# Two modulated layers: gated recurrence, causal attention and token-shift feed-forward blocks

A Trainium2 kernel in raw Bass, and a series of changes to it. Each change is traced through the code, then its result is given.

Eight items go through a software pipeline: `iterations` walks 40 slots per trip and, in each slot, calls `stage` for up to five items, item `i + 1 - n` at time `PERIOD * n + slot`. Each engine runs its own `stage` in that order, and the `T_` constants say at which time a step of an item is issued. SP moves inputs and reloads, Pool does layer-norm scaling and residual sums, the Scalar engine activations and copies out of PSUM, the Tensor engine matmuls and transposes, and the Vector engine statistics, scan, maxima and normalisation. Most buffers are single or two halves chosen by `q`, so an item's data are overwritten by a later item. Between engines only counted semaphores keep those reuses in order.

## The inputs

The reference program's inputs, by name, type and shape:

~~~text
L0_attn_x: float32 [8, 512, 128]
L0_attn_w_norm: float32 [128]
L0_attn_W_in: float32 [128, 96]
L0_attn_b_in: float32 [96]
L0_attn_W_x: float32 [32, 32]
L0_attn_b_x: float32 [32]
L0_attn_W_dt: float32 [32, 32]
L0_attn_b_dt: float32 [32]
L0_attn_W_out: float32 [32, 128]
L0_attn_b_out: float32 [128]
L0_ffn_W_r: float32 [128, 128]
L0_ffn_W_k: float32 [128, 128]
L0_ffn_W_v: float32 [128, 128]
L0_ffn_mu_r: float32 [128]
L0_ffn_mu_k: float32 [128]
L0_c: float32 [8, 128]
L0_wmod: float32 [128, 768]
L1_attn_Wq: float32 [128, 128]
L1_attn_Wk: float32 [128, 128]
L1_attn_Wv: float32 [128, 128]
L1_attn_Wo: float32 [128, 128]
L1_attn_bo: float32 [128]
L1_attn_denom_bias: float32 [1, 16, 1, 1]
L1_ffn_W_r: float32 [128, 128]
L1_ffn_W_k: float32 [128, 128]
L1_ffn_W_v: float32 [128, 128]
L1_ffn_mu_r: float32 [128]
L1_ffn_mu_k: float32 [128]
L1_c: float32 [8, 128]
L1_wmod: float32 [128, 768]
~~~

## The kernel

This version passes the check below. Parts that the changes do not touch are left out, as marked.

~~~python
from contextlib import ExitStack
import concourse.bass as bass
from concourse import mybir
ALU = mybir.AluOpType
ACT = mybir.ActivationFunctionType
AX_X = mybir.AxisListType.X
F32 = mybir.dt.float32
BF16 = mybir.dt.bfloat16
NB = 8
L = 512
D = 128
P = 128
NT = L // P
S = 32
H = 16
HD = D // H
HG = 4
NG = H // HG
NU = 10
HALF = 64
PARTS = 3
NS = PARTS * (PARTS + 1) // 2
KA = NS * HD
KB = KA + PARTS
NEG = -1.0e30
LOWEST = -3.0e38
LN_EPS = 1e-5
RMS_EPS = 1e-8
LOADS = 2 * (PARTS + 1)
READS = (1, 2, 3, 4, 6, 8, 10, 12, 14, 16)
NR = READS[-1]
WEIGH = ((0, 0, 256), (0, 256, 512), (1, 128, 320), (1, 320, 512), (2, 256, 512), (3, 384, 512))
PERIOD = NG * NU
DEPTH = 5
T_LOAD = 0
# ... lines 36 to 38 left out
T_MOD = 22
T_H = 25
T_SQ = 29
T_SUM = 33
T_RMS = 40
T_XH = 42
T_HN = 43
T_GATE0 = 44
T_UZG = 45
T_UDT = 48
T_SCAN = 50
# ... lines 50 to 61 left out
T_STD2 = 73
T_HAT2 = 74
T_HC1 = 76
T_Q = 78
T_K = 80
T_REST_Q = 80
T_REST_K = 85
T_PART2_Q = 82
T_PART2_K = 86
T_PART3_Q = 86
T_PART3_K = 87
T_V = 86
T_STORE = 88
T_STACK = 92
T_GATE1 = 101
T_ROW = 98
T_MAX = T_ROW + NU
T_COL = T_ROW + 2 * NU
T_PV = T_COL + NU + 1
T_TURN = T_PV + len(WEIGH)
T_LOAD_GB = T_TURN + NU * (NG - 1)
T_OC = T_TURN + NU * (NG - 1) + 8
T_X3 = T_OC + 7
T_LN3 = T_X3 + 1
T_STD3 = T_X3 + 3
T_GATE2 = T_X3 + 4
T_HAT3 = T_X3 + 5
T_HC2 = T_X3 + 7
T_DIFF1 = T_X3 + 8
T_MIX1 = T_X3 + 10
T_R1 = T_X3 + 12
T_K1 = T_X3 + 15
T_KV1 = T_X3 + 18
T_OUT = T_X3 + 19
assert T_OUT < PERIOD * DEPTH
def build(nc, x, w_in, w_norm, b_in, w_x, b_x, w_dt, b_dt, w_out, b_out, f0, c0T, wmod0,
          wqT, wkT, wvT, woT, bo, denom_bias, f1, c1T, wmod1, out):
    ctx = ExitStack()
    with ctx:
        def sb(name, shape, dt=F32):
            return ctx.enter_context(nc.sbuf_tensor(name, shape, dt))
        def bank(name):
            return ctx.enter_context(nc.psum_tensor(name, [P, 512], F32))
        mod_dram = nc.dram_tensor("mod_rows", (NB, 6 * D), F32).ap()
        q_dram = nc.dram_tensor("q_parts", (2, PARTS, HD, H, L), BF16).ap()
        k_dram = nc.dram_tensor("k_parts", (2, NS, HD, H, L), BF16).ap()
# ... lines 108 to 125 left out
        wk_sb = sb("wk_sb", [P, D])
        wv_sb = sb("wv_sb", [P, D])
        wo_sb = sb("wo_sb", [P, D])
        bo_sb = sb("bo_sb", [P, D])
        exp_bias = sb("exp_bias", [P, H])
        ffn_w = sb("ffn_w", [P, 2, 3, D])
        ffn_mu = sb("ffn_mu", [P, 2, 2])
        mod = sb("mod", [P, 2, 5, D])
        gb1 = sb("gb1", [P, D])
        x_in = sb("x_in", [P, 2, NT, D])
        stats = [sb(f"stats{n}", [P, NT, 6]) for n in range(4)]
        mean_var = [sb(f"mean_var{n}", [P, NT, 2]) for n in range(4)]
        var_eps = [sb(f"var_eps{n}", [P, NT]) for n in range(4)]
        rstd = [sb(f"rstd{n}", [P, NT]) for n in range(4)]
        x_hat = [sb(f"x_hat{n}", [P, NT, D]) for n in range(4)]
        h_tok = sb("h_tok", [P, NT, D])
        h_sq = sb("h_sq", [P, NT, D])
        h_sum = sb("h_sum", [P, NT])
        h_mean = sb("h_mean", [P, NT])
        h_rms = sb("h_rms", [P, NT])
        h_norm = h_sq
        hn_ch = sb("hn_ch", [P, L])
        w_out_g = sb("w_out_g", [S + 1, D])
        g_tanh = sb("g_tanh", [S, L])
        uz = sb("uz", [2 * S, L])
        u_tanh = sb("u_tanh", [S, L])
        dt_tanh = sb("dt_tanh", [S, L])
        keep = sb("keep", [S, L])
        feed = sb("feed", [S, L])
        state = sb("state", [S, L])
        y = sb("y", [S + 1, L])
        gate_raw, gate_sign, gate_abs, gate_size = (t[0:NB, :].rearrange("b (k c) -> b k c", k=4)
                                                    for t in (keep, feed, state, u_tanh))
        x1 = sb("x1", [P, NT, D])
        x2 = sb("x2", [P, NT, D])
        x_bo = sb("x_bo", [P, 2, NT, D])
        g_bo = sb("g_bo", [P, D])
        x3 = sb("x3", [P, NT, D])
        x4 = sb("x4", [P, NT, D])
        wo_g = sb("wo_g", [P, 2, D])
        wv_g0 = sb("wv_g0", [P, D])
        wv_g1 = sb("wv_g1", [P, D])
        h_ch = [sb(f"h_ch{n}", [P, 1 + L]) for n in range(3)]
        h_diff = [x_hat[1][:, :, :].rearrange("p t c -> p (t c)"), x_hat[3][:, :, :].rearrange("p t c -> p (t c)")]
        mix_k = h_diff
        ffn_out = [sb(f"ffn_out{n}", [P, NT, D]) for n in range(2)]
# ... lines 172 to 183 left out
        max_rows = sb("max_rows", [HG * PARTS * NT, 2, P], BF16)
        probs = sb("probs", [P, 2, NU, 512])
        o_heads = sb("o_heads", [P, L])
        denom = sb("denom", [P, NT, HG])
# ... lines 188 to 192 left out
        pv_bank = bank("pv_bank")
        front = bank("front")
        end = bank("end")
        turn = bank("turn")
# ... lines 197 to 201 left out
        ln2_stat ln2_mv ln2_rs ln2_hat ln3_stat ln3_mv ln3_rs ln3_hat
        h_scaled h_done h_sq_done h_sum_done rms_step hn_done gh_done xh_done wog_done wg0_done
        hn_ps hn_copied uzg_ps uz_done g_done udt_ps ut_done dt_done
        scan_step y_done out_ps x1_done
        hc0_ps hc0_done diff0_done mix0_done r0_ps r0_done k0_ps k0_done ksq0_done kv0_ps kv0_done x2_done
        hc1_ps hc1_done q_ps q_full k_ps k_full v_ps v_done
# ... lines 208 to 210 left out
        col_ready exp_done pv_done o_copied turn_ready denom_step o_norm
        oc_ps oc_done wo_ps x3_done
        hc2_ps hc2_done diff1_done mix1_done r1_ps r1_done k1_ps k1_done ksq1_done kv1_ps kv1_done
        x4_done out_stored waited""".split()
        s = {name: ctx.enter_context(nc.semaphore(name)) for name in names}
        def floor0(count):
            return max(count, 0) if isinstance(count, int) else count
        def stand_alone(eng, count):
            if not isinstance(count, int):
                eng.sem_inc(s["waited"], 1)
        def over(t):
            return t.unsqueeze(1).broadcast_to([t.shape[0], NT, t.shape[1]])
        def along(t):
            return t.unsqueeze(2).broadcast_to([P, NT, D])
        def tiles(t):
            return t.rearrange("p (t c) -> p t c", t=NT)
        def group_at(T, start):
            if 0 <= T - start < PERIOD:
                return (T - start) // NU, (T - start) % NU
            return None, None
        def iterations(eng, stage):
            def body(i, parity):
                for slot in range(PERIOD):
                    for n in range(DEPTH):
                        b = i + 1 - n
                        if not isinstance(b, int) or 0 <= b < NB:
                            stage(b, (parity + 1 - n) % 2, PERIOD * n + slot)
# ... lines 238 to 248 left out
        def _(sp):
            def load(dst, src, name):
                sp.dma_start(dst, src).then_inc(s[name], 16)
            def col(v, lo, hi):
                return v[lo:hi].rearrange("(p o) -> p o", o=1)
            def load_x(b, q):
                load(x_in[:, q], x[bass.ds(b, 1)].rearrange("o (t p) c -> p (o t) c", p=P), "x_loaded")
            sp.sem_inc(s["out_stored"], 16)
            load(c_sb[:, 0], c0T, "w_loaded")
# ... lines 258 to 266 left out
            load(w_xdt[S:2 * S, S:2 * S], w_dt, "w_loaded")
            load(b_xdt[0:S, :], col(b_x, 0, S), "w_loaded")
            load(b_xdt[S:2 * S, :], col(b_dt, 0, S), "w_loaded")
            load(w_out_sb[0:S, :], w_out, "w_loaded")
            load(w_out_sb[S:S + 1, :], b_out.rearrange("(o n) -> o n", o=1), "w_loaded")
            for dst, src in ((wq_sb, wqT), (wk_sb, wkT), (wv_sb, wvT), (wo_sb, woT)):
                load(dst[:, :], src, "w_loaded")
            load(bo_sb[:, :], bo.partition_broadcast(P), "w_loaded")
            load(exp_bias[:, :], denom_bias.rearrange("a h b c -> (a h b c)").partition_broadcast(P), "w_loaded")
            for n, f in enumerate((f0, f1)):
                for j in range(3):
                    load(ffn_w[:, n, j], f[j], "w_loaded")
                for j in range(2):
                    load(ffn_mu[:, n, j:j + 1], col(f[3 + j], 0, D), "w_loaded")
            sp.wait_ge(s["modrow_done"], 1)
            load(mod_dram.rearrange("b (k c) -> b k c", k=6), mod_row[:, :, :], "mod_stored")
            sp.wait_ge(s["mod_stored"], 16)
            sp.wait_ge(s["pool_const"], 7)
            def stage(b, q, T):
                if T == T_LOAD:
                    if not isinstance(b, int) or b > 0:
                        sp.wait_ge(s["x1_done"], floor0(b - 1))
                        stand_alone(sp, b)
                        sp.wait_ge(s["x_loaded"], 16 * b)
                        stand_alone(sp, b)
                        load_x(b, q)
                if T == T_MOD:
                    if not isinstance(b, int) or b > 0:
                        sp.wait_ge(s["mod_loaded"], 16 * b)
                        stand_alone(sp, b)
                    sp.wait_ge(s["wog1_done"], floor0(b - 1))
                    stand_alone(sp, b)
                    row = mod_dram[bass.ds(b, 1), 0:5 * D].rearrange("o n -> (o n)").partition_broadcast(P)
                    load(mod[:, q].rearrange("p k c -> p (k c)"), row, "mod_loaded")
                if T == T_LOAD_GB:
                    row = mod_dram[bass.ds(b, 1), 5 * D:].rearrange("o n -> (o n)").partition_broadcast(P)
                    load(gb1[:, :], row, "gb1_loaded")
                if T == T_STORE:
                    sp.wait_ge(s["part1_done"], 2 * (b + 1))
                    stand_alone(sp, b)
                    sp.wait_ge(s["part2_done"], 2 * (b + 1))
                    stand_alone(sp, b)
                    sp.wait_ge(s["part3_done"], 2 * (b + 1))
# ... lines 310 to 317 left out
                if T == T_STACK:
# ... lines 319 to 321 left out
                    stand_alone(sp, b)
                    sp.wait_ge(s["col_ready"], floor0(NU * NG * (b - 1)))
                    stand_alone(sp, b)
                    for half in range(2):
# ... lines 326 to 334 left out
                if k == 3:
                    G = NG * b + g
# ... lines 337 to 353 left out
        def _(pool):
# ... lines 355 to 371 left out
            def inv_std(n, b):
                pool.wait_ge(s[f"ln{n}_mv"], NT * (b + 1))
                stand_alone(pool, b)
                nc.gpsimd.tensor_scalar(var_eps[n][:, :], mean_var[n][:, :, 1], LN_EPS, None,
                                        ALU.add).then_inc(s[f"ln{n}_rs"], 1)
                pool.wait_ge(s[f"ln{n}_rs"], 2 * b + 1)
                stand_alone(pool, b)
                nc.gpsimd.tensor_tensor(rstd[n][:, :], var_eps[n][:, :], neg_half[:, :],
                                        ALU.pow).then_inc(s[f"ln{n}_rs"], 1)
            def diff(n, b):
                pool.wait_ge(s[f"hc{2 * n}_done"], b + 1)
                stand_alone(pool, b)
                nc.gpsimd.tensor_tensor(h_diff[n], h_ch[2 * n][:, 1:1 + L], h_ch[2 * n][:, 0:L],
                                        ALU.subtract).then_inc(s[f"diff{n}_done"], 1)
            def rest(n, b):
                pool.wait_ge(s["part1_done"], 2 * b + n + 1)
                stand_alone(pool, b)
                nc.gpsimd.tensor_tensor(qk_rest[:, n], qk_full[:, n], qk_part[:, n, 0],
                                        ALU.subtract).then_inc(s["rest_done"], 1)
            def last_part(n, b):
                pool.wait_ge(s["part2_done"], 2 * b + n + 1)
                stand_alone(pool, b)
                nc.gpsimd.tensor_tensor(qk_part[:, n, 2], qk_rest[:, n], qk_part[:, n, 1],
                                        ALU.subtract).then_inc(s["part3_done"], 1)
# ... lines 396 to 414 left out
            def stage(b, q, T):
                g, k = group_at(T, T_MAX)
                if k == 0:
                    max_parts(NG * b + g, g % 2)
                for n, std in enumerate((T_STD0, T_STD1, T_STD2, T_STD3)):
                    if T == std:
                        inv_std(n, b)
                if T == T_H:
# ... lines 423 to 425 left out
                    stand_alone(pool, b)
                    nc.gpsimd.tensor_tensor(x_hat[0][:, :, :], x_hat[0][:, :, :], over(mod[:, q, 1]),
                                            ALU.mult).then_inc(s["h_scaled"], 1)
                    pool.wait_ge(s["h_scaled"], b + 1)
                    stand_alone(pool, b)
                    nc.gpsimd.tensor_tensor(h_tok[:, :, :], x_hat[0][:, :, :], over(mod[:, q, 0]),
                                            ALU.add).then_inc(s["h_done"], 1)
                elif T == T_RMS:
                    pool.wait_ge(s["h_sum_done"], b + 1)
                    stand_alone(pool, b)
                    nc.gpsimd.tensor_scalar(h_mean[:, :], h_sum[:, :], 1.0 / D, RMS_EPS, ALU.mult,
                                            ALU.add).then_inc(s["rms_step"], 1)
                    pool.wait_ge(s["rms_step"], 2 * b + 1)
                    stand_alone(pool, b)
                    nc.gpsimd.tensor_tensor(h_rms[:, :], h_mean[:, :], neg_half[:, :],
                                            ALU.pow).then_inc(s["rms_step"], 1)
                    pool.wait_ge(s["rms_step"], 2 * b + 2)
                    stand_alone(pool, b)
                    nc.gpsimd.tensor_tensor(h_norm[:, :, :], h_tok[:, :, :], along(h_rms[:, :]),
                                            ALU.mult).then_inc(s["hn_done"], 1)
                elif T == T_XH:
                    nc.gpsimd.tensor_tensor(x_hat[0][:, :, :], h_tok[:, :, :], over(mod[:, q, 2]),
                                            ALU.mult).then_inc(s["gh_done"], 1)
                    pool.wait_ge(s["gh_done"], b + 1)
                    stand_alone(pool, b)
                    nc.gpsimd.tensor_tensor(x_in[:, q], x_hat[0][:, :, :], x_in[:, q],
                                            ALU.add).then_inc(s["xh_done"], 1)
                elif T == T_GATE0:
                    nc.gpsimd.tensor_tensor(w_out_g[:, :], w_out_sb[:, :], mod[0:S + 1, q, 2],
                                            ALU.mult).then_inc(s["wog_done"], 1)
                    nc.gpsimd.tensor_tensor(wv_g0[:, :], ffn_w[:, 0, 2], mod[:, q, 3],
                                            ALU.mult).then_inc(s["wg0_done"], 1)
                elif T == T_DIFF0:
                    diff(0, b)
                elif T == T_X2:
                    pool.wait_ge(s["kv0_done"], b + 1)
                    stand_alone(pool, b)
                    nc.gpsimd.tensor_tensor(x2[:, :, :], x1[:, :, :], ffn_out[0][:, :, :],
                                            ALU.add).then_inc(s["x2_done"], 1)
                if T == T_REST_Q:
                    rest(0, b)
                if T == T_REST_K:
                    rest(1, b)
                if T == T_PART3_Q:
                    last_part(0, b)
                if T == T_PART3_K:
                    last_part(1, b)
                if T == T_GATE1:
                    pool.wait_ge(s["x3_done"], floor0(b - 1))
                    stand_alone(pool, b)
                    pool.wait_ge(s["x2_done"], b + 1)
# ... lines 477 to 481 left out
                    nc.gpsimd.tensor_tensor(x_bo[:, q], x2[:, :, :], over(g_bo[:, :]),
                                            ALU.add).then_inc(s["xbo_done"], 1)
                    nc.gpsimd.tensor_tensor(wo_g[:, q], wo_sb[:, :], mod[:, q, 4],
                                            ALU.mult).then_inc(s["wog1_done"], 1)
# ... lines 486 to 492 left out
                elif T == T_OUT:
# ... lines 494 to 497 left out
                    nc.gpsimd.tensor_tensor(x4[:, :, :], x3[:, :, :], ffn_out[1][:, :, :],
                                            ALU.add).then_inc(s["x4_done"], 1)
            iterations(pool, stage)
        @block.scalar
        def _(act):
# ... lines 503 to 507 left out
            def to_channels(n, b, src):
                act.wait_ge(s[f"hc{n}_ps"], b + 1)
                nc.scalar.activation(h_ch[n][:, 1:1 + L], src[:, :], ACT.Identity,
                                     scale=mod_col[:, n, bass.ds(b, 1)],
                                     bias=mod_col[:, n + 3, bass.ds(b, 1)]).then_inc(s[f"hc{n}_done"], 1)
            def ffn_r(n, b, src):
                act.wait_ge(s[f"r{n}_ps"], b + 1)
                nc.scalar.activation(r_tanh[n][:, :], src[:, :], ACT.Tanh, scale=0.5)\
                    .then_inc(s[f"r{n}_done"], 1)
            def ffn_k(n, b, src):
                act.wait_ge(s[f"k{n}_ps"], b + 1)
                nc.scalar.activation(k_sq[n][:, :], src[:, :], ACT.Relu).then_inc(s[f"k{n}_done"], 1)
                act.wait_ge(s[f"k{n}_done"], b + 1)
                nc.scalar.activation(k_sq[n][:, :], k_sq[n][:, :], ACT.Square).then_inc(s[f"ksq{n}_done"], 1)
            def first_part(n, b):
                act.wait_ge(s[("q_full", "k_full")[n]], b + 1)
                nc.scalar.activation(qk_part[:, n, 0], qk_full[:, n], ACT.Copy).then_inc(s["part1_done"], 1)
            def second_part(n, b):
                act.wait_ge(s["rest_done"], 2 * b + n + 1)
                nc.scalar.activation(qk_part[:, n, 1], qk_rest[:, n], ACT.Copy).then_inc(s["part2_done"], 1)
            def stage(b, q, T):
                g, k = group_at(T, T_COL)
                if k is not None:
                    G = NG * b + g
                    if k == 0:
                        act.wait_ge(s["pv_done"], floor0(G - 1))
                    act.wait_ge(s["col_ready"], NU * G + k + 1)
                    nc.scalar.activation(probs[:, g % 2, k], col_bank[k % 2][:, :], ACT.Exp)\
                        .then_inc(s["exp_done"], 1)
# ... lines 537 to 539 left out
                elif T == T_HN:
                    act.wait_ge(s["hn_ps"], b + 1)
                    nc.scalar.activation(hn_ch[:, :], front[:, :], ACT.Copy).then_inc(s["hn_copied"], 1)
                elif T == T_UZG:
                    act.wait_ge(s["uzg_ps"], b + 1)
                    nc.scalar.activation(uz[:, :], front[0:2 * S, :], ACT.Identity, bias=b_uzg[0:2 * S, :])\
                        .then_inc(s["uz_done"], 1)
                    nc.scalar.activation(g_tanh[:, :], front[2 * S:3 * S, :], ACT.Tanh, scale=0.5,
                                         bias=b_uzg[2 * S:3 * S, :]).then_inc(s["g_done"], 1)
                elif T == T_UDT:
                    act.wait_ge(s["udt_ps"], b + 1)
                    nc.scalar.activation(dt_tanh[:, :], front[S:2 * S, :], ACT.Tanh, scale=0.5,
                                         bias=b_xdt[S:2 * S, :]).then_inc(s["dt_done"], 1)
                    nc.scalar.activation(u_tanh[:, :], front[0:S, :], ACT.Tanh, bias=b_xdt[0:S, :])\
                        .then_inc(s["ut_done"], 1)
                elif T == T_HC0:
                    to_channels(0, b, front)
                elif T == T_R0:
                    ffn_r(0, b, front)
                elif T == T_K0:
                    ffn_k(0, b, front)
                elif T == T_HC1:
                    to_channels(1, b, front)
                elif T == T_Q:
                    act.wait_ge(s["q_ps"], b + 1)
                    nc.scalar.activation(qk_full[:, 0], front[:, :], ACT.Copy, scale=HD ** -0.5)\
                        .then_inc(s["q_full"], 1)
                    first_part(0, b)
                elif T == T_K:
                    act.wait_ge(s["k_ps"], b + 1)
                    nc.scalar.activation(qk_full[:, 1], front[:, :], ACT.Copy).then_inc(s["k_full"], 1)
                    first_part(1, b)
                elif T == T_V:
                    act.wait_ge(s["pv_done"], floor0(NG * (b - 1)))
                    act.wait_ge(s["v_ps"], b + 1)
                    nc.scalar.activation(v_aug[:, q, :, :, 0:HD],
                                         end[:, :].rearrange("p (t h d) -> p t h d", t=NT, h=H),
                                         ACT.Copy).then_inc(s["v_done"], 1)
                elif T == T_OC:
                    act.wait_ge(s["oc_ps"], b + 1)
                    nc.scalar.activation(o_ch[:, :], end[:, :], ACT.Copy).then_inc(s["oc_done"], 1)
                elif T == T_HC2:
# ... lines 582 to 591 left out
                if k == 3:
                    G = NG * b + g
                    act.wait_ge(s["max_loaded"], floor0(16 * HG * (G - 1)))
                    act.wait_ge(s["max_ps"], G + 1)
                    nc.scalar.activation(max_rows[:, g % 2], turn_b[0:HG * PARTS * NT, 0:P],
                                         ACT.Copy).then_inc(s["max_copied"], 1)
                g, k = group_at(T, T_TURN)
                if k == 0:
                    G = NG * b + g
# ... lines 601 to 605 left out
        def _(pe):
            def turn4(src, dst, done):
                for t in range(NT):
                    mm = pe.transpose(dst[:, P * t:P * (t + 1)], src[:, t], ident[:, :])
                mm.then_inc(s[done], 1)
            def by_tile(dst, lhs, rhs, done):
                for t in range(NT):
                    mm = pe.matmul(dst[:, P * t:P * (t + 1)], lhs[:, P * t:P * (t + 1)], rhs,
                                   start=True, stop=True)
                mm.then_inc(s[done], 1)
# ... lines 616 to 628 left out
            def row_unit(b, q, g, k):
                G = NG * b + g
                read = NR * G + READS[k - 2] if k >= 2 else NR * (G - 1) + READS[NU - 2 + k]
                pe.wait_ge(s["row_read"], floor0(read))
                dst = row_bank[k % 2]
                def scores(c0, t, half, tile, start, stop):
                    rows = slice(HALF * half, HALF * half + KA)
                    return pe.matmul(dst[:, c0:c0 + P * (tile + 1)],
                                     q_stack[rows, q, t, P * tile:P * (tile + 1)],
                                     k_stack[rows, q, t, 0:P * (tile + 1)], start=start, stop=stop,
                                     skip_group_check=True)
# ... lines 640 to 648 left out
            def col_unit(b, q, g, k):
                G = NG * b + g
                if k == 0:
                    pe.wait_ge(s["max_loaded"], 16 * HG * (G + 1))
                pe.wait_ge(s["exp_done"], floor0(NU * G + k - 1))
                dst = col_bank[k % 2]
                def scores(c0, t, half, tile, start):
                    rows = slice(HALF * half, HALF * half + KB)
                    pe.matmul(dst[:, c0:c0 + L - P * tile], k_stack[rows, q, t, P * tile:P * (tile + 1)],
                              q_stack[rows, q, t, P * tile:L], start=start, stop=False,
                              skip_group_check=True)
                def mask(c0, m, stop):
                    return pe.matmul(dst[:, c0:c0 + P * m], identb[:, :],
                                     mask_col[:, 0:m, :].rearrange("p m c -> p (m c)"),
                                     start=False, stop=stop, skip_group_check=True)
# ... lines 664 to 676 left out
            def weigh(b, q, g, k):
                G = NG * b + g
                tile, lo, hi = WEIGH[k]
                if k == 0:
                    pe.wait_ge(s["o_copied"], G)
                    pe.wait_ge(s["exp_done"], NU * (G + 1))
                for head in range(HG):
                    unit, at = ((head, 0), (4 + head, 0), (8 + head % 2, 2 * P * (head // 2) - 2 * P),
# ... lines 685 to 691 left out
            def ffn_r(n, b, dst):
                pe.wait_ge(s[f"mix{n}_done"], 2 * b + 1)
                by_tile(dst, mix_r[n], ffn_w[:, n, 0], f"r{n}_ps")
            def ffn_k(n, b, dst):
                pe.wait_ge(s[f"r{n}_done"], b + 1)
                pe.wait_ge(s[f"mix{n}_done"], 2 * (b + 1))
                pe.matmul(dst[:, :], ffn_w[:, n, 1], mix_k[n], start=True, stop=True).then_inc(s[f"k{n}_ps"], 1)
            def stage(b, q, T):
# ... lines 700 to 708 left out
                if k == 3:
                    G = NG * b + g
                    pe.wait_ge(s["o_norm"], floor0(G - 2))
                    pe.wait_ge(s["max_split"], G + 1)
                    stand_alone(pe, G)
# ... lines 714 to 720 left out
                if k == 1:
                    G = NG * b + g
                    pe.wait_ge(s["max_copied"], min(G + 3, NG * NB) if isinstance(G, int) else G + 3)
                    pe.wait_ge(s["o_norm"], G)
                    pe.wait_ge(s["o_copied"], G + 1)
# ... lines 726 to 745 left out
                elif T == T_HC0:
                    pe.wait_ge(s["x1_done"], b + 1)
                    pe.wait_ge(s["ln1_hat"], NT * (b + 1))
                    turn4(x_hat[1], front, "hc0_ps")
# ... lines 750 to 769 left out
                elif T == T_V:
                    pe.wait_ge(s["kv1_done"], floor0(b - 2))
                    by_tile(end, h_ch[1][:, 1:], wv_sb[:, :], "v_ps")
                elif T == T_OC:
                    pe.wait_ge(s["v_done"], min(b + 3, NB) if isinstance(b, int) else b + 3)
                    pe.wait_ge(s["o_norm"], NG * (b + 1))
                    turn4(o_tok, end, "oc_ps")
                elif T == T_X3:
                    pe.wait_ge(s["oc_done"], b + 1)
                    pe.wait_ge(s["wog1_done"], b + 1)
                    by_tile(end, o_ch, wo_g[:, q], "wo_ps")
                elif T == T_HC2:
                    pe.wait_ge(s["x3_done"], b + 1)
                    pe.wait_ge(s["ln3_hat"], NT * (b + 1))
                    turn4(x_hat[3], end, "hc2_ps")
                elif T == T_R1:
                    ffn_r(1, b, end)
# ... lines 787 to 794 left out
        def _(dve):
# ... lines 796 to 801 left out
            dve.wait_ge(s["c_tanh_done"], 1)
            nc.vector.scalar_tensor_tensor(c_silu[:, :, :], c_tanh[:, :, :], 1.0, c_sb[:, :, :], ALU.add,
                                           ALU.mult).then_inc(s["gate_step"], 1)
            dve.wait_ge(s["gate_step"], 1)
# ... lines 806 to 808 left out
            nc.vector.tensor_copy(mod_row[:, 0], row_bank[0][0:NB, 0:D]).then_inc(s["gate_step"], 1)
            nc.vector.tensor_scalar(mod_row[:, 1], row_bank[0][0:NB, D:2 * D], 1.0, None, ALU.add)\
                .then_inc(s["gate_step"], 1)
            for n in range(2):
# ... lines 813 to 819 left out
            dve.wait_ge(s["gate_step"], 8)
            nc.vector.scalar_tensor_tensor(gate_abs, gate_sign, -1.0, gate_raw, ALU.add, ALU.mult)\
                .then_inc(s["gate_step"], 1)
            dve.wait_ge(s["gate_step"], 9)
            nc.vector.tensor_scalar(gate_size, gate_abs, 0.25, None, ALU.max).then_inc(s["gate_step"], 1)
            dve.wait_ge(s["gate_step"], 10)
            nc.vector.scalar_tensor_tensor(mod_row[:, 2:6], gate_sign, -1.0, gate_size,
                                           ALU.add, ALU.mult).then_inc(s["modrow_done"], 1)
            dve.wait_ge(s["modcol_ps"], 1)
            nc.vector.tensor_scalar(mod_col[:, 0:3], front[:, 0:3 * NB].rearrange("p (k b) -> p k b", k=3),
                                    1.0, None, ALU.add).then_inc(s["gate_step"], 1)
            nc.vector.tensor_copy(mod_col[:, 3:6], front[:, 3 * NB:6 * NB].rearrange("p (k b) -> p k b", k=3))\
                .then_inc(s["mod_ready"], 1)
            nc.vector.tensor_scalar(w_in_sb[:, :], w_in_sb[:, :], w_norm_sb[:, :], None, ALU.mult)\
# ... lines 834 to 849 left out
            def ln_stats(n, b, src, half):
                for t in range(2 * half, 2 * half + 2):
                    nc.vector.bn_stats(stats[n][:, t], src[:, t]).then_inc(s[f"ln{n}_stat"], 1)
                if half == 0:
                    return
                dve.wait_ge(s[f"ln{n}_stat"], NT * (b + 1))
                stand_alone(dve, b)
                for t in range(NT):
                    nc.vector.bn_aggr(mean_var[n][:, t], stats[n][:, t]).then_inc(s[f"ln{n}_mv"], 1)
            def normalize(n, b, src, half):
                dve.wait_ge(s[f"ln{n}_rs"], 2 * (b + 1))
                for t in range(2 * half, 2 * half + 2):
                    nc.vector.tensor_scalar(x_hat[n][:, t], src[:, t], mean_var[n][:, t, 0:1],
                                            rstd[n][:, t:t + 1], ALU.subtract,
                                            ALU.mult).then_inc(s[f"ln{n}_hat"], 1)
            def mix(n, b, dst, j):
                dve.wait_ge(s[f"diff{n}_done"], b + 1)
                nc.vector.scalar_tensor_tensor(dst[n], h_diff[n], ffn_mu[:, n, j:j + 1], h_ch[2 * n][:, 0:L],
                                               ALU.mult, ALU.add).then_inc(s[f"mix{n}_done"], 1)
            def ffn_gate(n, b, src):
                dve.wait_ge(s[f"r{n}_done"], b + 1)
                dve.wait_ge(s[f"kv{n}_ps"], b + 1)
                nc.vector.scalar_tensor_tensor(ffn_out[n][:, :, :], tiles(r_tanh[n][:, :]), 1.0,
                                               tiles(src[:, :]), ALU.add, ALU.mult)\
                    .then_inc(s[f"kv{n}_done"], 1)
            def masked_max(dst, src):
                keys = src.shape[1]
                nc.vector.tensor_tensor_reduce(src, src, mask_row[:, L - keys:], 1.0, LOWEST, ALU.add,
                                               ALU.max, dst).then_inc(s["row_read"], 1)
            def stage(b, q, T):
                g, k = group_at(T, T_ROW)
                if k is not None:
                    G = NG * b + g
                    if k == 0:
                        dve.wait_ge(s["max_split"], floor0(G - 1))
                    dve.wait_ge(s["row_ready"], NU * G + k + 1)
                    stand_alone(dve, G)
                    src, dst = row_bank[k % 2], row_max[:, g % 2]
                    if k < 4:
                        masked_max(dst[:, k, 3:4], src[:, :])
                    elif k < 8:
                        masked_max(dst[:, k - 4, 2:3], src[:, 0:3 * P])
                        masked_max(dst[:, k - 4, 0:1], src[:, 3 * P:])
                    else:
                        masked_max(dst[:, k - 8, 1:2], src[:, 0:2 * P])
                        masked_max(dst[:, k - 6, 1:2], src[:, 2 * P:])
                g, k = group_at(T, T_TURN)
                if k == 2:
                    G = NG * b + g
                    dve.wait_ge(s["turn_ready"], G + 1)
                    heads = turn[:, :].rearrange("p (t h c) -> p t h c", t=NT, h=HG)
                    nc.vector.tensor_tensor(denom[:, :, :], heads[:, :, :, HD],
                                            over(exp_bias[:, HG * g:HG * (g + 1)]), ALU.add)\
                        .then_inc(s["denom_step"], 1)
                    dve.wait_ge(s["denom_step"], 2 * G + 1)
                    nc.vector.reciprocal(denom_inv[:, :, :], denom[:, :, :]).then_inc(s["denom_step"], 1)
                    if g == 0:
                        dve.wait_ge(s["oc_ps"], b)
                    dve.wait_ge(s["denom_step"], 2 * G + 2)
                    dst = o_tok[:, :, D // NG * g:D // NG * (g + 1)].rearrange("p t (h d) -> p t h d", h=HG)
                    nc.vector.tensor_tensor(dst, heads[:, :, :, 0:HD],
                                            denom_inv[:, :, :].unsqueeze(3).broadcast_to([P, NT, HG, HD]),
                                            ALU.mult).then_inc(s["o_norm"], 1)
                for n, (src, ready) in enumerate(((x_in[:, q], "x_loaded"), (x1, "x1_done"), (x2, "x2_done"),
                                                  (x3, "x3_done"))):
                    start = (T_LN0, T_LN1, T_LN2, T_LN3)[n]
                    if T in (start, start + 1):
                        if T == start:
                            dve.wait_ge(s[ready], (16 if n == 0 else 1) * (b + 1))
                        ln_stats(n, b, src, T - start)
                    start = (T_HAT0, T_HAT1, T_HAT2, T_HAT3)[n]
                    if T in (start, start + 1):
                        normalize(n, b, src, T - start)
                if T == T_SUM:
                    dve.wait_ge(s["h_sq_done"], b + 1)
                    nc.vector.tensor_reduce(h_sum[:, :], h_sq[:, :, :], AX_X, ALU.add)\
                        .then_inc(s["h_sum_done"], 1)
                elif T == T_SCAN:
                    dve.wait_ge(s["dt_done"], b + 1)
                    nc.vector.tensor_scalar(keep[:, :], dt_tanh[:, :], -0.5, 0.5, ALU.mult, ALU.add)\
                        .then_inc(s["scan_step"], 1)
                    dve.wait_ge(s["ut_done"], b + 1)
                    nc.vector.scalar_tensor_tensor(feed[:, :], dt_tanh[:, :], 1.0, u_tanh[:, :], ALU.add,
                                                   ALU.mult).then_inc(s["scan_step"], 1)
                elif T == T_SCAN + 1:
                    dve.wait_ge(s["scan_step"], 3 * b + 2)
                    nc.vector.tensor_tensor_scan(state[:, :], keep[:, :], feed[:, :], 0.0, ALU.mult, ALU.add)\
                        .then_inc(s["scan_step"], 1)
                elif T == T_SCAN + 2:
                    dve.wait_ge(s["scan_step"], 3 * b + 3)
                    dve.wait_ge(s["g_done"], b + 1)
                    nc.vector.scalar_tensor_tensor(y[0:S, :], g_tanh[:, :], 1.0, state[:, :], ALU.add,
                                                   ALU.mult).then_inc(s["y_done"], 1)
                elif T == T_X1:
                    dve.wait_ge(s["xh_done"], b + 1)
                    dve.wait_ge(s["out_ps"], b + 1)
                    nc.vector.tensor_tensor(x1[:, :, :], x_in[:, q], tiles(front[:, :]), ALU.add)\
                        .then_inc(s["x1_done"], 1)
                elif T == T_MIX0:
                    mix(0, b, mix_r, 0)
                elif T == T_MIX0 + 1:
                    mix(0, b, mix_k, 1)
                elif T == T_KV0:
                    ffn_gate(0, b, front)
                elif T == T_X3:
                    dve.wait_ge(s["out_stored"], 16 * (b + 1))
                    dve.wait_ge(s["xbo_done"], b + 1)
                    dve.wait_ge(s["wo_ps"], b + 1)
                    nc.vector.tensor_tensor(x3[:, :, :], x_bo[:, q], tiles(end[:, :]), ALU.add)\
                        .then_inc(s["x3_done"], 1)
                elif T == T_MIX1:
                    mix(1, b, mix_r, 0)
                elif T == T_MIX1 + 1:
                    mix(1, b, mix_k, 1)
                elif T == T_KV1:
                    ffn_gate(1, b, end)
            iterations(dve, stage)
N_WEIGHTS = 4 + 9 + 4 + 2 + 2 * 5
_INS = ["L0_attn_x", "L0_attn_W_in", "L0_attn_w_norm", "L0_attn_b_in", "L0_attn_W_x", "L0_attn_b_x",
        "L0_attn_W_dt", "L0_attn_b_dt", "L0_attn_W_out", "L0_attn_b_out"]
_FFN = ["W_r", "W_k", "W_v", "mu_r", "mu_k"]
_TURNED = ("W_r", "W_k", "W_v", "Wq", "Wk", "Wv", "Wo", "_c")
def kernel(**inputs):
# ... lines 973 to 978 left out
    def give(name):
        a = _np.asarray(inputs[name])
        if name.endswith(("Wq", "Wk")):
            a = a.reshape(H, HD, D).transpose(1, 0, 2).reshape(D, D)
        if name.endswith(_TURNED):
            a = a.T
        a = _np.ascontiguousarray(a)
        arrays[f"in_{name}"] = a
        return nc.dram_tensor(f"in_{name}", a.shape, _mybir.dt.from_np(a.dtype), kind="ExternalInput").ap()
# ... lines 988 to 993 left out
    out = nc.dram_tensor("out", (NB, L, D), F32, kind="ExternalOutput").ap()
# ... lines 995 to 998 left out
~~~

## The check

Each version is built for the chip and then run in the instruction-level simulator with its race detector on. The run must end, and the outputs must be finite and agree with the reference within bounds. A version can fail by a data race (a PSUM bank conflict among them), a semaphore race, a deadlock, NaN or inf, wrong values, a read of memory that it has not written, or a refusal by the build. The simulator fills memory that was never written with NaN and refuses most reads of bytes that still belong to an earlier tile.

## Change 1, to the kernel above

~~~diff
--- before.py
+++ after.py
@@ -903,8 +903,6 @@
                         .then_inc(s["denom_step"], 1)
                     dve.wait_ge(s["denom_step"], 2 * G + 1)
                     nc.vector.reciprocal(denom_inv[:, :, :], denom[:, :, :]).then_inc(s["denom_step"], 1)
-                    if g == 0:
-                        dve.wait_ge(s["oc_ps"], b)
                     dve.wait_ge(s["denom_step"], 2 * G + 2)
                     dst = o_tok[:, :, D // NG * g:D // NG * (g + 1)].rearrange("p t (h d) -> p t h d", h=HG)
                     nc.vector.tensor_tensor(dst, heads[:, :, :, 0:HD],
~~~

The change removes the Vector engine's wait on `oc_ps` before the first group of an item writes `o_tok`. Two things are to be checked: whether the previous item's `turn4(o_tok, end, "oc_ps")` precedes, in the Tensor engine's order, the work that raises `turn_ready` to `G + 1`, and whether that `turn_ready` wait orders the `o_tok` write behind the transposes' reads.

With `T_TURN` at 135, `T_OC` is 135 + 30 + 8 = 173. `iterations` runs the slots in order and, within a slot, `n` from 0 to 4. In iteration i = b + 2, item b - 1 (n = 4) meets `T_OC` at slot 13. Item b (n = 3) starts its first turn group in the same trip: the Tensor engine's `k == 1` branch, which waits `o_copied` at `G + 1`, falls at T = 136, slot 16, and the Vector engine's `k == 2` at slot 17. The four transposes of `o_tok` are therefore issued three slots before the work that fills `turn`.

The Vector engine still runs `dve.wait_ge(s["turn_ready"], G + 1)` ahead of `denom`, the reciprocal and the `o_tok` write. The PSUM page of the Trainium skill states that matmuls start and complete in program order, and a transpose is a matmul. So `turn_ready` at `G + 1` means that item b - 1's transposes have completed and have read `o_tok`; `oc_ps` has reached b by then. For b = 0 the removed wait asked for 0. The write stays ordered.

Verdict: it passes the check.

Result: the version passed the check.

## Change 2, on top of change 1

~~~diff
--- before.py
+++ after.py
@@ -80,8 +80,8 @@
 T_PV = T_COL + NU + 1
 T_TURN = T_PV + len(WEIGH)
 T_LOAD_GB = T_TURN + NU * (NG - 1)
-T_OC = T_TURN + NU * (NG - 1) + 8
-T_X3 = T_OC + 7
+T_OC = T_TURN + NU * (NG - 1) + 12
+T_X3 = T_OC + 3
 T_LN3 = T_X3 + 1
 T_STD3 = T_X3 + 3
 T_GATE2 = T_X3 + 4
@@ -144,6 +144,7 @@
         h_mean = sb("h_mean", [P, NT])
         h_rms = sb("h_rms", [P, NT])
         h_norm = h_sq
+        x_plus_h = x_hat[0]
         hn_ch = sb("hn_ch", [P, L])
         w_out_g = sb("w_out_g", [S + 1, D])
         g_tanh = sb("g_tanh", [S, L])
@@ -285,7 +286,7 @@
             def stage(b, q, T):
                 if T == T_LOAD:
                     if not isinstance(b, int) or b > 0:
-                        sp.wait_ge(s["x1_done"], floor0(b - 1))
+                        sp.wait_ge(s["xh_done"], floor0(b - 1))
                         stand_alone(sp, b)
                         sp.wait_ge(s["x_loaded"], 16 * b)
                         stand_alone(sp, b)
@@ -448,7 +449,7 @@
                                             ALU.mult).then_inc(s["gh_done"], 1)
                     pool.wait_ge(s["gh_done"], b + 1)
                     stand_alone(pool, b)
-                    nc.gpsimd.tensor_tensor(x_in[:, q], x_hat[0][:, :, :], x_in[:, q],
+                    nc.gpsimd.tensor_tensor(x_plus_h[:, :, :], x_hat[0][:, :, :], x_in[:, q],
                                             ALU.add).then_inc(s["xh_done"], 1)
                 elif T == T_GATE0:
                     nc.gpsimd.tensor_tensor(w_out_g[:, :], w_out_sb[:, :], mod[0:S + 1, q, 2],
@@ -941,7 +942,7 @@
                 elif T == T_X1:
                     dve.wait_ge(s["xh_done"], b + 1)
                     dve.wait_ge(s["out_ps"], b + 1)
-                    nc.vector.tensor_tensor(x1[:, :, :], x_in[:, q], tiles(front[:, :]), ALU.add)\
+                    nc.vector.tensor_tensor(x1[:, :, :], x_plus_h[:, :, :], tiles(front[:, :]), ALU.add)\
                         .then_inc(s["x1_done"], 1)
                 elif T == T_MIX0:
                     mix(0, b, mix_r, 0)
~~~

The change issues `T_OC` four slots later with `T_X3` unmoved, keeps the sum for `T_X1` in `x_plus_h`, an alias of `x_hat[0]`, and gates the reload of `x_in` on `xh_done`. Two things are to be checked: whether `x_hat[0]` holds item b's sum until `T_X1` reads it, and whether some remaining wait orders the next item's first `o_tok` write behind `turn4(o_tok, end, "oc_ps")`.

Pool now adds in place at `T_XH`: `x_plus_h` is `x_hat[0]`, and `T_X1` waits `xh_done` at `b + 1` before reading it. That add is also the last touch of the `x_in` half, so the reload is covered. The next item's `normalize` rewrites `x_hat[0]` under a wait on `ln0_rs`; `x1_done` does not guard the sum, and only slot order on the Vector queue can keep it. A loss there would show when outputs are compared, after the run; a race ends the run sooner.

`T_OC` is now 135 + 30 + 12 = 177. In iteration i = b + 2, item b - 1 (n = 4) meets it at slot 17, where item b (n = 3) is at T = 137, the Vector engine's `k == 2`. Its `turn_ready` wait reaches Tensor work of slot 16, its `row_ready` wait for row unit 9 the n = 3 call of slot 17. `turn4(o_tok, end, "oc_ps")` follows both in the n = 4 call, and the version it starts from has no `oc_ps` wait on the Vector engine. Item b's write of columns 0 to 31 of `o_tok` is unordered against those transposes' reads.

Verdict: it fails with a data race.

Result: the version failed with a data race.

~~~text
RaceCondition: Single-core race (core 0)
WRITE(o_tok) without proper synchronization with prior op READ(o_tok) which is PE instruction #563, but this WRITE is only synchronized with PE instructions through #558.
Prior Instruction I-3575 :  PE Matmult wait:S[o_norm]>=R[PE_tmp_3260] out=[dt.float32@end_set:[[512, 128], [1, 128]]] in=[dt.float32@ident_set:[[128, 128], [1, 128]], dt.float32@o_tok_set:[[512, 128], [1, 128]]] start_tensor_calc=True stop_tensor_calc=True is_transpose=True tile_size=(128, 128) tile_position=(0, 0) 
Current Instruction I-6724 : DVE TensorTensor wait:S[denom_step]>=R[DVE_tmp_6721] out=[dt.float32@o_tok_set:[[512, 128], [128, 4], [1, 32]]] in=[dt.float32@turn_set:[[512, 128], [32, 16], [1, 8]], dt.float32@denom_inv_set:[[16, 128], [1, 16], [0, 8]]] op=AluOpType.mult  update:S[o_norm]++1
~~~

## Change 3, to the kernel above

~~~diff
--- before.py
+++ after.py
@@ -285,7 +285,7 @@
             def stage(b, q, T):
                 if T == T_LOAD:
                     if not isinstance(b, int) or b > 0:
-                        sp.wait_ge(s["x1_done"], floor0(b - 1))
+                        sp.wait_ge(s["xh_done"], floor0(b - 1))
                         stand_alone(sp, b)
                         sp.wait_ge(s["x_loaded"], 16 * b)
                         stand_alone(sp, b)
~~~

The change makes the load that refills a half of `x_in` wait on `xh_done` instead of `x1_done`, with the same count. Two things are to be checked: whether `xh_done` at `b - 1` names the item that last used that half, and whether the read of `x_in[:, q]` at `T_X1` for that item is ordered before `load_x` writes there.

`xh_done` rises once per item, on Pool's add at `T_XH`, which reads and writes `x_in[:, q]`. Items alternate between the two halves, so item b's load refills the half of item b - 2, and that item's add brings the count to `b - 1`. The count names the right item, and the add's own accesses have ended when it arrives.

At `T_X1` the Vector engine reads the same `x_in[:, q]`. Its first wait is `xh_done` at its own item plus one, so the read begins behind the very increment that releases the reload. Take items 0 and 2, both in one half. Once `xh_done` is 1 and `x_loaded` shows the loads of items 0 and 1, SP issues `load_x` for item 2. Item 0's `T_X1` still has `out_ps` at 1 to wait for. Reload and read both follow the same event, and neither waits for the other: `x1_done`, which marked the end of the read, is out of the load's waits. The DMA can replace item 0's sum with item 2's input before or during the add, a data race on `x_in`.

Verdict: it fails with a data race.

Result: the version failed with a data race.

~~~text
RaceCondition: Single-core race (core 0)
READ(x_in) without proper synchronization with prior op WRITE(x_in) that updates x_loaded to 48, but this READ only waited on x_loaded >= 32. The prior op is SDMA packets on HWDGE queue of SP (qSPDynamicHW) engines 0,1,2,3,4,5,6,7,8,9,10,11,12,13,14,15 (#34 on engine 0).
Prior Instruction I-98 :  SP DMACopy wait:S[x_loaded]>=32 out=[dt.float32@x_in_set:[[1024, 128], [128, 4], [1, 128]]] in=[dt.float32@in_L0_attn_x_set+131072:[[128, 128], [16384, 4], [1, 128]]] queue=qSPDynamicHW mode=Copy oob_is_err=True cce_op=AluOpType.bypass single_packet=False ant_dge_precooked=True  update:S[x_loaded]+=16
[cut]
~~~
